# A change to a kernel

A Trainium2 kernel in raw Bass for eight cores. Each change is traced through the code before it is run; then its result is given, and at the end why.

## The inputs

From the reference program:

~~~python
kernel_name = 'mk_seq_postln_d4_jaxref_r8_7d17a3'
~~~

The reference program's inputs, by name, type and shape, before any split over the cores:

~~~text
L0_attn_x: float32 [16, 256, 128]
L0_attn_Wq: float32 [128, 128]
L0_attn_bq: float32 [128]
L0_attn_Wdown: float32 [128, 32]
L0_attn_bdown: float32 [32]
L0_attn_Wup: float32 [32, 256]
L0_attn_bup: float32 [256]
L0_attn_Wout: float32 [128, 128]
L0_attn_bout: float32 [128]
L0_ffn_wg1: float32 [128, 32]
L0_ffn_bg1: float32 [32]
L0_ffn_wg2: float32 [32, 8]
L0_ffn_w_in: float32 [8, 128, 256]
L0_ffn_w_out: float32 [8, 256, 128]
L1_attn_w_down_q: float32 [64, 128]
L1_attn_w_down_kv: float32 [64, 128]
L1_attn_w_up_q: float32 [1024, 64]
L1_attn_w_up_k: float32 [1024, 64]
L1_attn_w_up_v: float32 [1024, 64]
L1_attn_w_out: float32 [128, 1024]
L1_attn_ln_scale: float32 [128]
L1_attn_ln_bias: float32 [128]
L1_ffn_g_shared: float32 [128]
L1_ffn_W1_s: float32 [2, 128, 512]
L1_ffn_b1_s: float32 [2, 512]
L1_ffn_W2_s: float32 [2, 512, 128]
L1_ffn_b2_s: float32 [2, 128]
L1_ffn_g_routed: float32 [128]
L1_ffn_W1_r: float32 [8, 128, 512]
L1_ffn_b1_r: float32 [8, 512]
L1_ffn_W2_r: float32 [8, 512, 128]
L1_ffn_b2_r: float32 [8, 128]
L1_ffn_centroids: float32 [128, 8]
L2_attn_in_proj_w: float32 [512, 128]
L2_attn_conv_w: float32 [256, 4]
L2_attn_conv_b: float32 [256]
L2_attn_x_proj_w: float32 [40, 256]
L2_attn_dt_proj_w: float32 [256, 8]
L2_attn_dt_proj_b: float32 [256]
L2_attn_A_log: float32 [256, 16]
L2_attn_D: float32 [256]
L2_attn_out_proj_w: float32 [128, 256]
L2_ffn_shared_w1: float32 [512, 128]
L2_ffn_shared_w2: float32 [128, 512]
L2_ffn_experts_w1: float32 [8, 512, 128]
L2_ffn_experts_w2: float32 [8, 128, 512]
L2_ffn_gate_w: float32 [8, 128]
L3_attn_Wq: float32 [128, 128]
L3_attn_bq: float32 [128]
L3_attn_Wk: float32 [128, 128]
L3_attn_bk: float32 [128]
L3_attn_Wv: float32 [128, 128]
L3_attn_bv: float32 [128]
L3_attn_Wo: float32 [128, 128]
L3_attn_bo: float32 [128]
L3_ffn_w_gate: float32 [352, 128]
L3_ffn_w_up: float32 [352, 128]
L3_ffn_w_down: float32 [128, 352]
~~~

## The kernel

This version passes the check below. Parts that the changes do not touch are left out, as marked.

~~~python
from collections import namedtuple
from contextlib import ExitStack
import concourse.bass as bass
from concourse import mybir
F32, F32R, BF16 = mybir.dt.float32, mybir.dt.float32r, mybir.dt.bfloat16
ALU = mybir.AluOpType
ACT = mybir.ActivationFunctionType
AX = mybir.AxisListType
P = 128
NCORES = 8
SEQS, T, D = 16, 256, 128
S = SEQS // NCORES
NTOK = S * T
# ... lines 14 to 19 stand in the diff
class Room(ExitStack):
    def __init__(self, nc, tag, side):
        super().__init__()
        self.nc, self.tag, self.side = nc, tag, side
    def __call__(self, name, shape, dt=F32):
        return self.enter_context(self.nc.sbuf_tensor(f"{self.tag}_{name}", shape, dt, side=self.side))
class Chain:
    def __init__(self, eng, sem):
        self.eng, self.sem, self.k = eng, sem, 0
    def __call__(self, ins):
        self.k += 1
        ins.then_inc(self.sem, 1)
        self.eng.wait_ge(self.sem, self.k)
# ... lines 33 to 36 left out
class Tail:
    def __init__(self, prog, room, s, out_ps, turn_ps, gain=1):
        self.nc, self.prog, self.s, self.out_ps, self.turn_ps, self.gain = prog.nc, prog, s, out_ps, turn_ps, gain
        self.x = prog.X[:, s * KC:(s + 1) * KC, :]
        self.cols = slice(s * T, (s + 1) * T)
        def sem(name):
            return prog.semaphore(f"{room.tag}_{name}{s}")
        self.st, self.mv = room(f"stats{s}", [P, KC, 6]), room(f"meanvar{s}", [P, KC, 2])
        self.ve, self.rs = room(f"var{s}", [P, KC]), room(f"rstd{s}", [P, KC])
        self.y_ps, self.ve_done, self.rs_done, self.x_done = (sem("out_ready"), sem("var_ready"), sem("rstd_ready"),
                                                             sem("x_ready"))
        self.xt_ps, self.xh_kept = sem("xT_ready"), sem("xh_kept")
    def pe_residual(self):
        scaled = self.prog.idF if self.gain == 1 else self.prog.id2
# ... lines 51 to 68 left out
    def act(self, act):
        act.wait_ge(self.xt_ps, 1)
        act.activation(self.prog.XH[:, self.cols], self.turn_ps, ACT.Copy).then_inc(self.xh_kept, 1)
    def pe(self, pe):
        pe.wait_ge(self.x_done, 1)
# ... lines 74 to 79 stand in the diff
        self.group_sems = []
    def build(self):
        nc = self.nc
        with ExitStack() as c:
            self.X = c.enter_context(nc.sbuf_tensor("X", [P, NTILE, D], F32))
            self.XH = c.enter_context(nc.sbuf_tensor("XH", [P, NTOK], F32R))
            self.XL = c.enter_context(nc.sbuf_tensor("XL", [P, NTOK], F32R))
            self.idF = c.enter_context(nc.sbuf_tensor("idF", [P, P], F32))
# ... lines 88 to 93 stand in the diff
            def room(tag, side):
                return c.enter_context(Room(nc, tag, side))
            a0_room = room("a0", "right")
            a0_setup, a0 = self.head_attention(a0_room)
            a1_room, f0_room = room("a1", "left"), room("f0", "left")
            (a1_setup, a1_late_setup), a1 = self.latent_attention(a1_room)
            f0_setup, f0 = self.mixture(f0_room, "mlp", ACT.Gelu, 0, 2, turned=False)
            self.run(a0(self.load_x(a0_setup)), f0_setup, a1_setup, a1_late_setup)
# ... lines 102 to 106 left out
            self.run(a1(), f1_setup)
            a1_room.close()
            m2_room = room("m2", "left")
            m2_setups, m2 = self.selective_scan(m2_room)
            self.run(f1(), *m2_setups)
            f1_room.close()
            f2_room = room("f2", "right")
            f2_setup, f2 = self.mixture(f2_room, "logits", ACT.Silu, 1, 4, high_by="vector")
# ... lines 115 to 125 stand in the diff
    def run(self, main, *setups):
        nc = self.nc
        def ahead(engine):
            def programs(eng, parts=slice(None)):
                for setup in setups[parts]:
                    setup[Engines._fields.index(engine)](eng)
            return programs
        with nc.Block() as block:
            @block.sync
            def _(sp):
                main.sync(sp, ahead("sync"))
            @block.gpsimd
            def _(pool):
                main.gpsimd(pool, ahead("gpsimd"))
            @block.scalar
            def _(act):
                main.scalar(act, ahead("scalar"))
            @block.tensor
            def _(pe):
                main.tensor(pe, ahead("tensor"))
            @block.vector
            def _(dve):
                main.vector(dve, ahead("vector"))
        nc.clear_and_free_semaphores(self.group_sems)
        nc.all_engine_barrier()
        self.group_sems = []
    def keep_running(self, bank, n):
        for _ in range(n):
            self.nc.tensor.matmul(bank[:, 0:T], self.still[:, 0:P], self.still[:], start=True, stop=True)
# ... lines 155 to 157 left out
    def norm_stats(self, link, y, st, mv, ve, n, eps):
        v = self.nc.vector
        for t in range(n):
            ins = v.bn_stats(st[:, t, :], y[:, t, :])
# ... lines 162 to 164 left out
        for t in range(n):
            ins = v.bn_aggr(mv[:, t, :], st[:, t, :])
# ... lines 167 to 169 left out
    def load_x(self, first):
        nc, I = self.nc, self.ins
        xt_loaded, self.still_set = self.semaphore("xt_loaded"), self.semaphore("still_set")
# ... lines 173 to 182 left out
        def gpsimd(pool):
            pool.memset(self.still[:], 0.0).then_inc(self.still_set, 1)
            pool.memset(self.mhalf[:], -0.5)
            first.gpsimd(pool)
# ... lines 187 to 191 left out
        def vector(dve):
            first.vector(dve, 0)
            dve.wait_ge(self.x_high, 1)
            dve.tensor_tensor(self.XL[:], xt_in, self.XH[:].bitcast(F32), ALU.subtract).then_inc(self.x_low, 1)
            first.vector(dve, 1)
        return Engines(sync, gpsimd, scalar, first.tensor, vector)
    def head_attention(self, sb):
        nc, I, ps = self.nc, self.ins, self.ps
        H, DH, DL = 16, 8, 32
        SCALE = 1.0 / float(DH) ** 0.5
        def sem(name):
            return self.semaphore("a0_" + name)
        def both(make, name, *a):
            return [make(f"{name}{s}", *a) for s in range(S)]
        NW = 2 * D + DL
        NU = 3 * D
        w_in, up_in = sb("w_in", [P, NW]), sb("up_in", [DL, NU])
# ... lines 209 to 212 left out
        w_loaded, up_loaded, tables_loaded, loaded = (sem("weights_loaded"), sem("raising_loaded"), sem("tables_loaded"),
# ... lines 214 to 222 left out
        def setup_scalar(act, part):
            if part == 0:
                act.dma_start(w_in[:], I["a0_w"]).then_inc(w_loaded, 16)
            else:
                act.wait_ge(up_loaded, 16)
                act.activation(uh[:], up_in[:], ACT.Copy).then_inc(up_high, 1)
        def setup_vector(dve, part):
            if part == 0:
                dve.wait_ge(w_loaded, 16)
                dve.tensor_copy(wh[:], w_in[:]).then_inc(w_high, 1)
                dve.wait_ge(w_high, 1)
                dve.tensor_tensor(wl[:], w_in[:], wh[:].bitcast(F32), ALU.subtract).then_inc(w_low, 1)
            else:
                dve.wait_ge(up_high, 1)
                dve.tensor_tensor(ul[:], up_in[:], uh[:].bitcast(F32), ALU.subtract).then_inc(up_low, 1)
        setup = Engines(setup_sync, idle, setup_scalar, idle, setup_vector)
        def main(load):
            lat_h, lat_l = both(sb, "lat_h", [DL, T], F32R), both(sb, "lat_l", [DL, T], F32R)
            rope_t, qkv = both(sb, "rope_t", [P, 4, T]), both(sb, "qkv", [P, 3, T])
            ktok, qtok = sb("ktok", [P, NTILE, D]), sb("qtok", [P, H, DH])
# ... lines 243 to 249 stand in the diff
            vtok = [bD[n // KC][:, n % KC * P:(n % KC + 1) * P] for n in range(NTILE)]
            score = [bA[0][:, H * H:], bC[0][:, H * H:], bA[1][:, H * H:], bB[0][:, 0:H * H]]
            BY_POOL = NTILE - 1
            SUMMED_BY_PE, BLENT_BY_PE = (0, 1, 3), (0, 2)
            SHIFTED = (2, 0, 1, 3)
            q_ps, lat_ps, k_ps, v_ps = both(sem, "q_ready"), both(sem, "latent_ready"), both(sem, "k_ready"), both(sem, "v_projected")
            lat_split, lat_half = both(sem, "latent_split"), both(sem, "latent_high")
            products, qk_done = both(sem, "rope_products"), both(sem, "qk_ready")
            tok_ps, tok_kept, v_done = sem("token_major_ready"), sem("token_major_kept"), both(sem, "v_ready")
            vtok_ps = both(sem, "v_token_major_ready")
            by_pool, prod_done, s_ps = sem("pool_products_ready"), sem("qk_products_ready"), sem("scores_ready")
            shifted, exp_done, pv_done, o_ps = sem("scores_shifted"), sem("exp_done"), sem("pv_products_ready"), sem("blends_ready")
            on_done, ont_ps, ont_kept = both(sem, "normalised"), both(sem, "outT_ready"), both(sem, "outT_kept")
# ... lines 263 to 272 left out
            def gpsimd(pool, ahead):
                load.gpsimd(pool)
                for s in range(S):
                    for k in range(2):
                        pool.wait_ge(products[s], k + 1)
                        pool.tensor_tensor(qkv[s][:, k, :], rope_t[s][:, 2 * k, :], rope_t[s][:, 2 * k + 1, :],
                                           ALU.add).then_inc(qk_done[s], 1)
                n = BY_POOL
                pool.wait_ge(tok_kept, n + 1)
                pool.tensor_tensor(prod[:, n, :].rearrange("p (d h g) -> p d h g", d=DH, h=H),
                                   qtok[:].rearrange("p h d -> p d h").unsqueeze(3).broadcast_to([P, DH, H, H]),
                                   ktok[:, n, :].rearrange("p (d g) -> p d g", d=DH).unsqueeze(2).broadcast_to([P, DH, H, H]),
                                   ALU.mult).then_inc(by_pool, 1)
                ahead(pool)
                for s in range(S):
                    tail[s].pool(pool)
# ... lines 289 to 515 left out
    def mixture(self, sb, router, act_fn, n_shared, ht, rms=False, biases=False, turned=True,
                high_by="scalar"):
        nc, I, ps, tag = self.nc, self.ins, self.ps, sb.tag
        NR = 8
        NE = n_shared + NR
        H = ht * P
        NU = NE * ht
        NB = NTOK
        HP, HR = 4, 4
        small = H <= 2 * P
        RAW, WR = (4, 6) if small else (3, 3)
# ... lines 527 to 534 left out
        def sem(name):
            return self.semaphore(f"{tag}_{name}")
# ... lines 537 to 540 left out
        w_in = sb("w_in", [P, RAW, 2 * H])
# ... lines 542 to 642 left out
            def gpsimd(pool, ahead):
                def low(e):
                    pool.wait_ge(w_high, e - EARLY + 1)
                    pool.tensor_tensor(w_l[:, e % WR, :], w_in[:, e % RAW, :], w_h[:, e % WR, :].bitcast(F32),
                                       ALU.subtract).then_inc(w_low, 1)
                if rms:
                    pool.wait_ge(sse, 1)
                    pool.tensor_tensor(rs[:], ve[:], self.mhalf[:, 0:NTILE], ALU.pow).then_inc(rrs, 1)
                for e in range(NE):
                    if e + EARLY < NE:
                        low(e + EARLY)
                    r = e - n_shared
                    if acc_count(r) > 1 and 0 <= r < NR - 1:
                        pool.wait_ge(o_read, r + 1)
                        pool.wait_ge(acc_done, acc_count(r) - 1)
                        pool.tensor_tensor(acc[:], acc[:], tmp[:, r % 2, :], ALU.add).then_inc(acc_done, 1)
                    for k in range(e * ht, (e + 1) * ht):
                        ahead(pool, pieces(k))
                ahead(pool, slice(1))
                for s in range(S):
                    tail[s].pool(pool)
# ... lines 664 to 826 left out
                def wide(m):
                    return m[:].unsqueeze(2).broadcast_to([P, NTILE, NR])
# ... lines 829 to 948 left out
    def latent_attention(self, sb):
        nc, I, ps = self.nc, self.ins, self.ps
        H, DH = 16, 64
        SCALE = 1.0 / float(DH) ** 0.5
        NJ = H * DH // P
        HPC = P // DH
        HPB = 4
# ... lines 956 to 965 left out
        def sem(name):
            return self.semaphore("a1_" + name)
# ... lines 968 to 975 left out
        loaded, up_high, wd_high = sem("constants_loaded"), sem("up_high"), sem("down_high")
# ... lines 977 to 1001 left out
        def main():
# ... lines 1003 to 1005 left out
            RT, NP = 4, 6
            chunks = up_in[:].rearrange("p n (j t) -> p (n j) t", t=T)
            ot, qk = chunks[:, 0:NJ, :], chunks[:, NJ:NJ + RT, :]
# ... lines 1009 to 1039 left out
                return (g - 1, g) if 0 <= g < NG and g % 2 == 1 else ()
            def turned_at(c):
# ... lines 1042 to 1047 stand in the diff
            STATS0, NORM0, LOW0 = OUT0 + 1, OUT0 + 2, OUT0 + 3
# ... lines 1049 to 1055 stand in the diff
                for c in range(STEPS):
                    for r in range(2) if c < NG else ():
                        m = 2 * c + r
                        pool.wait_ge(rt_done, m + 1)
                        if m >= RT:
                            pool.wait_ge((qlow_done, klow_done)[r], (m - RT) // 2 + 1)
                            if r:
                                pool.wait_ge(hi_done, m - RT + 1)
                        pool.tensor_tensor(qk[:, m % RT, :], rt[:, m % RT, 0:T], rt[:, m % RT, T:2 * T], ALU.add).then_inc(add_done, 1)
                    if 1 <= c <= NG:
                        g = c - 1
# ... lines 1067 to 1072 stand in the diff
                        ahead(pool)
                tail[1].pool(pool)
            def scalar(act, ahead):
                for i in range(S):
                    act.wait_ge(hf_done, i + 1)
                    act.activation(hh[:, i * T:(i + 1) * T], hf[:, i * T:(i + 1) * T], ACT.Copy).then_inc(hh_done, 1)
                for i in range(S):
                    act.wait_ge(c_ps, i + 1)
                    act.activation(C[:, :, i * T:(i + 1) * T], ps[bLAT[i]][:].rearrange("p (r t) -> p r t", r=2),
                                   ACT.Copy).then_inc(ch_done, 1)
                def exp(n):
# ... lines 1084 to 1086 left out
                    act.activation(pt[:, n % NP, :], ps[bST[n % 2]][:], ACT.Exp, scale=SCALE).then_inc(exp_done, 1)
# ... lines 1088 to 1093 left out
                def turned(w):
# ... lines 1095 to 1101 left out
                for c in range(STEPS):
# ... lines 1103 to 1111 left out
                    if batch_at(c) is not None:
# ... lines 1113 to 1116 left out
                        act.activation(nm[:, b % 2, :], ps[bM][:, 0:T], ACT.Copy).then_inc(nm_kept, 1)
                    for i, k, half in values_at(c):
                        act.wait_ge(v_ps, values_before(i, k, half) + 1)
                        if i:
                            act.wait_ge(pv_done, (half + 1) * H // 2)
                        bank = bMISC if i else bPV[k]
                        act.activation(va[:, k, half * 8:(half + 1) * 8, 0:DH], ps[bank][:].rearrange("p (h d) -> p h d", d=DH),
# ... lines 1124 to 1129 stand in the diff
                ahead(act)
                turned(LAST_TURNS[1])
                tail[1].act(act)
            def tensor(pe, ahead):
                issued = {"values": 0, "turns": 0}
                self.keep_running(ps[bMISC], 44)
                pe.wait_ge(xn_done, 1)
                for t in range(NTILE):
# ... lines 1138 to 1147 left out
                def project(g, r):
# ... lines 1149 to 1153 left out
                    cols, col = slice(i * T, (i + 1) * T), slice(j * P, (j + 1) * P)
# ... lines 1155 to 1159 left out
                def values(i, k, half):
# ... lines 1161 to 1168 left out
                    bank = bMISC if i else bPV[k]
                    t, col = slice(i * T + k * P, i * T + (k + 1) * P), slice(half * 512, (half + 1) * 512)
# ... lines 1171 to 1294 left out
            def vector(dve, ahead):
# ... lines 1296 to 1323 left out
                def q_low(g):
                    dve.wait_ge(hi_done, 2 * g + 1)
                    v.tensor_tensor(QL[:, g % RQK, :], qk[:, 2 * g % RT, :], QH[:, g % RQK, :].bitcast(F32),
                                    ALU.subtract).then_inc(qlow_done, 1)
                def maximum(g, u):
                    n = 2 * g + u
                    dve.wait_ge(s_ps, n + 1)
                    col = u * DH + n % HPB
                    v.tensor_reduce(negm[:, n // HPB % 2, :, col:col + 1], ps[bM][:].rearrange("p (t k) -> p t k", t=KC),
                                    AX.X, ALU.max, negate=True).then_inc(max_done, 1)
                def normalise(g):
                    i, j = divmod(g, NJ)
# ... lines 1336 to 1339 left out
                    v.reciprocal(rec[:], heads[:, :, :, DH]).then_inc(rec_done, 1)
                    dve.wait_ge(rec_done, g + 1)
                    if i:
# ... lines 1343 to 1348 stand in the diff
                        for r in range(2):
                            product(c, r)
                    if 0 <= x < NG:
                        maximum(x, 0)
                    if 1 <= c <= NG:
                        q_low(c - 1)
# ... lines 1355 to 1360 stand in the diff
                    if c == STATS0:
                        tail[0].dve_stats(dve, link)
# ... lines 1363 to 1373 left out
    def selective_scan(self, sb):
        nc, I, ps = self.nc, self.ins, self.ps
        NST, KCONV, NCH = 16, 4, 2
        NB = NTOK
# ... lines 1378 to 1380 left out
        def sem(name):
            return self.semaphore("m2_" + name)
        w_in, wh, wl = sb("w_in", [P, 4 * P]), sb("wh", [P, 4 * P], F32R), sb("wl", [P, 4 * P], F32R)
        xp_w, dt_w, out_w = sb("xp_w", [P, NCH, P]), sb("dt_w", [P, NCH * P]), sb("out_w", [P, NCH, D])
        sel = sb("sel", [64, 2 * NST * P], F32R)
        cw, cvec, a_log, am = sb("cw", [P, NCH, KCONV]), sb("cvec", [P, NCH, 3]), sb("a_log", [P, NCH, NST]), sb("a", [P, NCH, NST])
        w_loaded, loaded, sel_loaded, w_high = (sem("weights_loaded"), sem("constants_loaded"), sem("selectors_loaded"),
# ... lines 1388 to 1405 left out
        def main():
            sz, xt, delta, dx, cv = (sb(n, [P, NCH, NB]) for n in ("sz", "xt", "delta", "dx", "cv"))
            bc, bc_hi, dbl = sb("bc", [64, NB], F32R), sb("bc_hi", [64, NB], F32R), sb("dbl", [P, NB])
            ab, en, rl, one, lw = (sb(n, [P, NCH, NB]) for n in ("abs", "en", "relu", "one", "log"))
# ... lines 1410 to 1428 left out
            def gpsimd(pool, ahead):
                ahead(pool)
                for q in range(NQ):
                    n = q // NCH
                    pool.wait_ge(h_done, q + 1)
                    pool.wait_ge(c_kept, n + 1)
                    if q >= RC:
                        pool.wait_ge(sum_done, q - RC + 1)
                    pool.tensor_tensor(hc[:, q % RC, :], h[:, q % RH, :], cs[:, n % 2, :], ALU.mult).then_inc(hc_done, 1)
                for s in range(S):
                    tail[s].pool(pool)
# ... lines 1440 to 1600 left out
    def window_attention(self, sb):
        nc, I, ps = self.nc, self.ins, self.ps
        W, H = 3, 16
        DH = D // H
        SCALE = 1.0 / 8.0 ** 0.5
        PAST = -1e30
        def sem(name):
            return self.semaphore("a3_" + name)
        def both(make, name, *a):
            return [make(f"{name}{s}", *a) for s in range(S)]
        w_in = sb("w_in", [P, 3 * D])
# ... lines 1612 to 1615 left out
        w_loaded, loaded, w_high = sem("weights_loaded"), sem("constants_loaded"), sem("weights_high")
        def setup_sync(sp):
            sp.dma_start(w_in[:], I["a3_w"]).then_inc(w_loaded, 16)
            rest = ((wo, "a3_wo"), (bo, "a3_bo"), (vec, "a3_vec"), (heads, "a3_heads"), (one_row, "one_row"))
# ... lines 1620 to 1632 left out
        def main():
            q = both(sb, "q", [P, T])
            prod, e, pv = both(sb, "prod", [P, W, T]), both(sb, "e", [P, W, T]), both(sb, "pv", [P, W, T])
            m, den, o, on = (both(sb, n, [P, T]) for n in ("m", "den", "o", "on"))
            rec, recw = both(sb, "rec", [P, KC, H]), both(sb, "recw", [P, KC, H, DH])
            bA, bB, bC, bD = [ps[0], ps[4]], [ps[1], ps[5]], [ps[2], ps[6]], [ps[3], ps[7]]
# ... lines 1639 to 1650 left out
            def gpsimd(pool, ahead):
                for s in range(S):
                    pool.wait_ge(qk_kept[s], 1)
                    pool.tensor_tensor(prod[s][:, 2, :], q[s][:], kp[s][:, 0:T], ALU.mult).then_inc(prod2_done[s], 1)
                for s in range(S):
                    pool.wait_ge(exp_done[s], 1)
                    pool.wait_ge(v_kept[s], 1)
                    pool.tensor_tensor(pv[s][:, 2, :], e[s][:, 2, :], vp[s][:, 0:T], ALU.mult)
                    pool.tensor_tensor(pv[s][:, 1, :], e[s][:, 1, :], vp[s][:, 1:T + 1], ALU.mult).then_inc(pv_done[s], 1)
                for s in range(S):
                    tail[s].pool(pool)
                ahead(pool)
            def scalar(act, ahead):
                for s in range(S):
                    act.wait_ge(qk_ps[s], 1)
                    act.activation(q[s][:], bA[s][:, 0:T], ACT.Identity, bias=vec[:, 0:1])
                    act.activation(kp[s][:, W - 1:], bA[s][:, T:2 * T], ACT.Identity, bias=vec[:, 1:2]).then_inc(qk_kept[s], 1)
# ... lines 1668 to 1679 stand in the diff
                    mm3(nc, bA[s][:, T:2 * T], wh[:, D:2 * D], wl[:, D:2 * D], xh, xl).then_inc(qk_ps[s], 1)
                for s in range(S):
                    xh, xl = self.XH[:, s * T:(s + 1) * T], self.XL[:, s * T:(s + 1) * T]
                    mm3(nc, bB[s][:, 0:T], wh[:, 2 * D:], wl[:, 2 * D:], xh, xl).then_inc(v_ps[s], 1)
                for s in range(S):
                    pe.wait_ge(prod_done[s], 1)
# ... lines 1686 to 1692 stand in the diff
                        mm = nc.tensor.matmul(bD[s][:, t * H:(t + 1) * H], den[s][:, t * P:(t + 1) * P], self.idF[:, 0:P:DH],
                                              start=True, stop=True)
                    mm.then_inc(dent_ps[s], 1)
                for s in range(S):
                    pe.wait_ge(rec_done[s], 1)
                    for t in range(KC):
                        mm = nc.tensor.matmul(bD[s][:, T + t * P:T + (t + 1) * P],
                                              recw[s][:, t, :, :].rearrange("p h d -> p (h d)"), self.idF[:],
# ... lines 1701 to 1711 left out
            def vector(dve, ahead):
# ... lines 1713 to 1735 left out
                for s in range(S):
                    dve.wait_ge(inverted[s], 1)
                    v.tensor_copy(recw[s][:], rec[s][:].unsqueeze(3).broadcast_to([P, KC, H, DH])).then_inc(rec_done[s], 1)
                for s in range(S):
                    dve.wait_ge(pv0_done[s], 1)
                    dve.wait_ge(pv_done[s], 1)
                    v.tensor_reduce(o[s][:], pv[s][:].rearrange("p j t -> p t j"), AX.X, ALU.add).then_inc(o_done[s], 1)
                for s in range(S):
                    dve.wait_ge(o_done[s], 1)
                    dve.wait_ge(rec_ps[s], 1)
                    v.tensor_tensor(on[s][:], o[s][:], bD[s][:, T:2 * T], ALU.mult).then_inc(on_done[s], 1)
# ... lines 1747 to 1750 left out
                ahead(dve)
            return Engines(sync, gpsimd, scalar, tensor, vector)
# ... lines 1753 to 1865 stand in the diff
                                                         both(sem, "silu_done"), both(sem, "h_done"))
            hqt_ps, hqt_kept = both(sem, "hqT_ready"), both(sem, "hqT_kept")
# ... lines 1868 to 1875 left out
            def gpsimd(pool, ahead):
                for s in range(S):
# ... lines 1878 to 1893 stand in the diff
                def silu(s, t):
                    act.wait_ge(gu_ps[s], t + 1)
                    act.activation(sl[s][:, t, :], bank[s][t][:, 0:NI], ACT.Silu).then_inc(silu_done[s], 1)
# ... lines 1897 to 1901 left out
                    silu(1, t)
# ... lines 1903 to 1919 stand in the diff
                        m = nc.tensor.transpose(bank[s][0][:, t * P:(t + 1) * P], xq[s][:, t, :], self.idF[:])
                    m.then_inc(xqt_ps[s], 1)
                def gate_up(s, t):
                    pe.wait_ge(xqt_kept[s], 1)
                    for half, w in ((0, wg), (2, wu)):
                        m = nc.tensor.matmul(bank[s][half + t][:, 0:NI], xqt[s][:, t * P:(t + 1) * P], w[:, 0:NI],
# ... lines 1926 to 1932 stand in the diff
                for t in range(KC):
                    gate_up(1, t)
                pe.wait_ge(zeros, S)
                for s in range(S):
                    pe.wait_ge(h_done[s], 1)
                    self.keep_running(bank[s][3], (55, 16)[s])
                    pe.wait_ge(q_done[s], 2)
# ... lines 1940 to 1951 left out
            def vector(dve, ahead):
                v = nc.vector
                link = Chain(dve, chain)
                def scaled(s, n):
                    def done(ins):
                        ins.then_inc(scale_done[s], 1)
# ... lines 1958 to 1972 stand in the diff
                        m = v.tensor_tensor(h[s][:, t * NI:(t + 1) * NI], bank[s][2 + t][:, 0:NI], sl[s][:, t, :], ALU.mult)
                    m.then_inc(h_done[s], 1)
                for s in range(S):
# ... lines 1976 to 1988 stand in the diff
    f = np.arange(n_t, dtype=np.float32)[:, None] * inv[None, :]
    return np.cos(f).astype(np.float32), np.sin(f).astype(np.float32)
def layout_weights(inp):
# ... lines 1992 to 1998 left out
    H, DH, DL = 16, 8, 32
    swap = np.arange(D).reshape(H, 2, DH // 2)[:, ::-1, :].reshape(-1)
    wq, wd = f["L0_attn_Wq"], f["L0_attn_Wdown"]
# ... lines 2002 to 2015 left out
    sign = np.where(np.arange(D) % DH < DH // 2, -1, 1).astype(np.float32)
# ... lines 2017 to 2073 left out
    wd = cat([f["L3_ffn_w_down"], np.zeros((D, 384 - 352), np.float32)], 1)
# ... lines 2075 to 2088 left out
    ins = {k[3:]: nc.dram_tensor(k, v.shape, mybir.dt.from_np(v.dtype), kind="ExternalInput").ap()
           for k, v in arrays[0].items()}
# ... lines 2091 to 2094 left out
~~~

## The check

Each version is built for the chip and then run in the instruction-level simulator with its race detector on. The run must end, and the outputs must be finite and agree with the reference within bounds. A version can fail by a data race, a semaphore race, a deadlock, NaN or inf, wrong values, a read of memory that it has not written, or a refusal by the build. The simulator fills memory that was never written with NaN and refuses most reads of bytes that still belong to an earlier tile.

## Change 1, to the kernel above

~~~diff
--- before.py
+++ after.py
@@ -14,6 +14,8 @@
 KC = T // P
 NTILE = NTOK // P
 LN_EPS = 1e-5
+NI = 352
+WIDE = (NI + P - 1) // P * P
 Engines = namedtuple("Engines", "sync gpsimd scalar tensor vector")
 def idle(eng):
     pass
@@ -74,6 +76,48 @@
         for t in range(KC):
             m = self.nc.tensor.transpose(self.turn_ps[:, t * P:(t + 1) * P], self.x[:, t, :], self.prog.idF[:])
         m.then_inc(self.xt_ps, 1)
+class Fp4:
+    BL = 16
+    MAGIC = 1.5 * 2.0 ** 22
+    SPLIT = 2.0 ** 22 + 1.0
+    BELOW = 1.0 - 2.0 ** -24
+    def __init__(self, nc, room, tag, n):
+        self.nc = nc
+        self.ab, self.v, self.u, self.w, self.r, self.sg, self.ss = (
+            room(f"{name}{tag}", [P, n]) for name in ("abs", "scaled", "upper", "rest", "code", "sign", "signscale"))
+        self.am, self.sc, self.rsc = (room(f"{name}{tag}", [P, n // self.BL]) for name in ("absmax", "scale", "rscale"))
+    def wide(self, t, N):
+        return t[:, 0:N // self.BL].unsqueeze(2).broadcast_to([P, N // self.BL, self.BL])
+    def blocks(self, t):
+        return t.rearrange("p (b k) -> p b k", k=self.BL)
+    def act_sign(self, act, src, N, done):
+        act.activation(self.ab[:, 0:N], src, ACT.Abs).then_inc(done, 1)
+        act.activation(self.sg[:, 0:N], src, ACT.Sign).then_inc(done, 1)
+    def pool_signed_scale(self, pool, N, done):
+        pool.tensor_tensor(self.blocks(self.ss[:, 0:N]), self.blocks(self.sg[:, 0:N]), self.wide(self.sc, N),
+                           ALU.mult).then_inc(done, 1)
+    def dve_scale(self, link, src, N, scale_done):
+        v, B = self.nc.vector, N // self.BL
+        link(v.tensor_reduce(self.am[:, 0:B], self.blocks(src), AX.X, ALU.max, apply_absolute_value=True))
+        link(v.tensor_scalar(self.sc[:, 0:B], self.am[:, 0:B], 1.0 / 6.0, 1e-12, ALU.mult, ALU.max))
+        scale_done(v.reciprocal(self.rsc[:, 0:B], self.sc[:, 0:B]))
+    def dve_scaled(self, link, N):
+        v = self.nc.vector
+        v_, u_ = self.v[:, 0:N], self.u[:, 0:N]
+        link(v.tensor_tensor(self.blocks(v_), self.blocks(self.ab[:, 0:N]), self.wide(self.rsc, N), ALU.mult))
+        link(v.tensor_scalar(u_, v_, self.BELOW, 1.0, ALU.mult, ALU.max))
+    def dve_parts(self, link, N):
+        v = self.nc.vector
+        v.tensor_scalar(self.r[:, 0:N], self.v[:, 0:N], self.BELOW, self.MAGIC, ALU.mult, ALU.add)
+        link(v.scalar_tensor_tensor(self.w[:, 0:N], self.u[:, 0:N], self.SPLIT, self.u[:, 0:N], ALU.mult, ALU.subtract))
+    def dve_sum(self, link, N):
+        v = self.nc.vector
+        u_, w_, r_ = self.u[:, 0:N], self.w[:, 0:N], self.r[:, 0:N]
+        link(v.scalar_tensor_tensor(w_, u_, self.SPLIT, w_, ALU.mult, ALU.subtract))
+        link(v.scalar_tensor_tensor(r_, r_, self.MAGIC + 1.0, w_, ALU.min, ALU.add))
+    def dve_rounded(self, out, N, view=lambda t: t):
+        return self.nc.vector.scalar_tensor_tensor(out, view(self.r[:, 0:N]), self.MAGIC + 1.0, view(self.ss[:, 0:N]),
+                                                   ALU.subtract, ALU.mult)
 class Program:
     def __init__(self, nc, ins, out):
         self.nc, self.ins, self.out = nc, ins, out
@@ -88,6 +132,7 @@
             self.id2 = c.enter_context(nc.sbuf_tensor("id2", [P, P], F32))
             self.mhalf = c.enter_context(nc.sbuf_tensor("mhalf", [P, 8], F32))
             self.still = c.enter_context(nc.sbuf_tensor("still", [P, T], BF16))
+            self.wq = c.enter_context(nc.sbuf_tensor("wq", [P, 3 * WIDE], F32))
             self.pad = c.enter_context(nc.sbuf_tensor("pad", [P, 1], F32))
             self.ps = [c.enter_context(nc.psum_tensor(f"bank{i}", [P, 512], F32)) for i in range(8)]
             self.out_done = [nc.alloc_semaphore(name=f"out_done{s}") for s in range(S)]
@@ -115,11 +160,11 @@
             self.run(m2(), f2_setup)
             m2_room.close()
             f3_room, a3_room = room("f3", "left"), room("a3", "left")
-            f3_setups, f3 = self.fp4_mlp(f3_room)
+            f3_turns, f3 = self.fp4_mlp(f3_room)
             a3_setup, a3 = self.window_attention(a3_room)
-            self.run(f2(), a3_setup, *f3_setups)
+            self.run(f2(), a3_setup)
             f2_room.close()
-            self.run(a3())
+            self.run(a3(), f3_turns())
             a3_room.close()
             self.run(f3())
             f3_room.close()
@@ -243,7 +288,8 @@
             prod = sb("prod", [P, NTILE, H * H * DH])
             s_, mx, pe_ = sb("s", [P, NTILE, H, H]), sb("mx", [P, NTILE, H]), sb("p", [P, NTILE, H, H])
             den, rec = sb("den", [P, NTILE, H]), sb("rec", [P, NTILE, H])
-            on, ot = sb("on", [P, NTILE, H, DH]), both(sb, "ot", [P, T])
+            on = rope_t[1][:, 0:2, :].rearrange("p k (n h d) -> p (k n) h d", h=H, d=DH)
+            ot = both(sb, "ot", [P, T])
             bA, bB, bC, bD = ([ps[4 * s + n] for s in range(S)] for n in range(4))
             tail = [Tail(self, sb, s, bD[s][:, 0:T], bD[s][:, T:2 * T]) for s in range(S)]
             tok = [(bA, bC)[n % KC][n // KC] for n in range(NTILE)]
@@ -1042,6 +1088,14 @@
                 g = c - SCORE_LAG - 5
                 return g // 2 if 0 <= g < NG - 2 and g % 2 == 0 else None
             LAST_TURNS = (NG // 2 - 2, NG // 2 - 1)
+            fw, fw_in = Fp4(nc, sb, "w", WIDE), sb("fw_in", [P, 3 * WIDE])
+            fw_loaded, fw_sign, fw_scale, fw_scaled, fw_signscale, fw_rounded, fw_chain = (
+                sem("mlp_loaded"), sem("mlp_sign"), sem("mlp_scale"), sem("mlp_scaled"), sem("mlp_signscale"), sem("mlp_rounded"),
+                sem("mlp_chain"))
+            PIECES = 5
+            SIGN_AT, SIGNSCALE_AT = (2, 7, 11), (5, 9, 15)
+            def third(k):
+                return slice(k * WIDE, (k + 1) * WIDE)
             def projected_early(c):
                 return c < NG and c > 0 and len(weighed_at(c - 1)) > 0
             OUT0 = NJ + SCORE_LAG + 4
@@ -1049,7 +1103,9 @@
             def values_before(i, k, half):
                 return i * 2 * KC + half * KC + k
             def sync(sp, ahead):
+                sp.dma_start(fw_in[:], I["f3_w"]).then_inc(fw_loaded, 16)
                 ahead(sp)
+                sp.wait_ge(fw_loaded, 16)
             def gpsimd(pool, ahead):
                 pool.wait_ge(ve_done, 1)
                 pool.tensor_tensor(rs[:], ve[:], self.mhalf[:, 0:NTILE], ALU.pow).then_inc(rs_done, 1)
@@ -1067,6 +1123,13 @@
                         pool.wait_ge(hi_done, 2 * g + 2)
                         pool.tensor_tensor(KL[:, g % RQK, :], qk[:, (2 * g + 1) % RT, :], KH[:, g % RQK, :].bitcast(F32),
                                            ALU.subtract).then_inc(klow_done, 1)
+                    if c in SIGNSCALE_AT:
+                        k = SIGNSCALE_AT.index(c)
+                        pool.wait_ge(fw_sign, 2 * k + 2)
+                        pool.wait_ge(fw_scale, k + 1)
+                        if k:
+                            pool.wait_ge(fw_rounded, k)
+                        fw.pool_signed_scale(pool, WIDE, fw_signscale)
                     if c == STATS0:
                         tail[0].pool(pool)
                     if c == NG:
@@ -1124,6 +1187,13 @@
                                        ACT.Copy).then_inc(v_kept, 1)
                     if turned_at(c) is not None:
                         turned(turned_at(c))
+                    if c in SIGN_AT:
+                        k = SIGN_AT.index(c)
+                        act.wait_ge(fw_loaded, 16)
+                        if k:
+                            act.wait_ge(fw_scaled, k)
+                            act.wait_ge(fw_signscale, k)
+                        fw.act_sign(act, fw_in[:, third(k)], WIDE, fw_sign)
                     if c == LOW0:
                         tail[0].act(act)
                 turned(LAST_TURNS[0])
@@ -1343,6 +1413,28 @@
                         dve.wait_ge(ot_ps, j // 2 + 1)
                     v.tensor_tensor(o[:, :, HPC * j:HPC * (j + 1), :], heads[:, :, :, 0:DH],
                                     rec[:].unsqueeze(3).broadcast_to([P, KC, HPC, DH]), ALU.mult).then_inc(on_done, 1)
+                fw_link = Chain(dve, fw_chain)
+                def quantise(n):
+                    k, part = divmod(n, PIECES)
+                    def scaled(ins):
+                        ins.then_inc(fw_scale, 1)
+                        dve.wait_ge(fw_scale, k + 1)
+                    if part == 0:
+                        dve.wait_ge(fw_loaded, 16)
+                        if k:
+                            dve.wait_ge(fw_signscale, k)
+                        fw.dve_scale(fw_link, fw_in[:, third(k)], WIDE, scaled)
+                    if part == 1:
+                        dve.wait_ge(fw_sign, 2 * k + 1)
+                        fw.dve_scaled(fw_link, WIDE)
+                        dve.sem_inc(fw_scaled, 1)
+                    if part == 2:
+                        fw.dve_parts(fw_link, WIDE)
+                    if part == 3:
+                        fw.dve_sum(fw_link, WIDE)
+                    if part == 4:
+                        dve.wait_ge(fw_signscale, k + 1)
+                        fw.dve_rounded(self.wq[:, third(k)], WIDE).then_inc(fw_rounded, 1)
                 for c in range(STEPS):
                     x = c - MAX_LAG
                     if c < NG and not projected_early(c):
@@ -1355,6 +1447,8 @@
                     if 0 <= x < NG:
                         maximum(x, 1)
                     for n, y in enumerate(weighed_at(c)):
+                        if y < 3 * PIECES:
+                            quantise(y)
                         normalise(y)
                         if projected_early(c + 1):
                             product(c + 1, n)
@@ -1668,12 +1762,11 @@
                 for s in range(S):
                     act.wait_ge(v_ps[s], 1)
                     act.activation(vp[s][:, W - 1:], bB[s][:, 0:T], ACT.Identity, bias=vec[:, 2:3]).then_inc(v_kept[s], 1)
+                ahead(act)
                 for s in range(S):
                     act.wait_ge(shifted[s], 1)
                     act.activation(e[s][:], e[s][:], ACT.Exp, scale=SCALE).then_inc(exp_done[s], 1)
-                ahead(act)
             def tensor(pe, ahead):
-                ahead(pe)
                 for s in range(S):
                     xh, xl = self.XH[:, s * T:(s + 1) * T], self.XL[:, s * T:(s + 1) * T]
                     mm3(nc, bA[s][:, 0:T], wh[:, 0:D], wl[:, 0:D], xh, xl)
@@ -1686,7 +1779,8 @@
                     nc.tensor.matmul(bC[s][:], heads[:], prod[s][:, 0:2, :].rearrange("p j t -> p (j t)"), start=True, stop=True)
                     pe.wait_ge(prod2_done[s], 1)
                     nc.tensor.matmul(bA[s][:, 0:T], heads[:], prod[s][:, 2, :], start=True, stop=True).then_inc(s_ps[s], 1)
-                self.keep_running(bD[0], 26)
+                ahead(pe)
+                self.keep_running(bD[0], 14)
                 for s in range(S):
                     pe.wait_ge(den_done[s], 1)
                     for t in range(KC):
@@ -1753,113 +1847,40 @@
         return setup, main
     def fp4_mlp(self, sb):
         nc, I, ps = self.nc, self.ins, self.ps
-        BL = 16
-        NI = 352
-        NCH = (NI + P - 1) // P
-        NIP = NCH * P
+        NCH = WIDE // P
+        NIP = WIDE
         NH = KC * NI
         NX = KC * D
-        NWQ = 3 * NIP // S
-        assert NWQ <= NH and NI % BL == 0
-        MAGIC = 1.5 * 2.0 ** 22
-        SPLIT = 2.0 ** 22 + 1.0
-        BELOW = 1.0 - 2.0 ** -24
         def sem(name):
             return self.semaphore("f3_" + name)
         def both(make, name, *a):
             return [make(f"{name}{s}", *a) for s in range(S)]
-        def wide(t, N):
-            return t[:, 0:N // BL].unsqueeze(2).broadcast_to([P, N // BL, BL])
-        def split16(t):
-            return t.rearrange("p (b k) -> p b k", k=BL)
-        ab, v_, u_, w_, r_, sg, ss_ = (both(sb, n, [P, NH]) for n in ("abs", "scaled", "upper", "rest", "code", "sign",
-                                                                      "signscale"))
-        am, sc, rsc = (both(sb, n, [P, NH // BL]) for n in ("absmax", "scale", "rscale"))
-        w_in, wq = sb("w_in", [P, 3 * NIP]), sb("wq", [P, 3 * NIP])
-        loaded, w_chain = sem("weights_loaded"), sem("weights_chain")
-        w_sign, w_scale, w_signscale = both(sem, "weights_sign"), both(sem, "weights_scale"), both(sem, "weights_signscale")
-        def sign(act, s, src, N, done):
-            act.activation(ab[s][:, 0:N], src, ACT.Abs).then_inc(done[s], 1)
-            act.activation(sg[s][:, 0:N], src, ACT.Sign).then_inc(done[s], 1)
-        def signed_scale(pool, s, N, signs, scales, done):
-            pool.wait_ge(*signs)
-            pool.wait_ge(*scales)
-            pool.tensor_tensor(split16(ss_[s][:, 0:N]), split16(sg[s][:, 0:N]), wide(sc[s], N), ALU.mult).then_inc(done[s], 1)
-        def code_scale(link, s, src, N, scale_done):
-            v = nc.vector
-            link(v.tensor_reduce(am[s][:, 0:N // BL], split16(src), AX.X, ALU.max, apply_absolute_value=True))
-            link(v.tensor_scalar(sc[s][:, 0:N // BL], am[s][:, 0:N // BL], 1.0 / 6.0, 1e-12, ALU.mult, ALU.max))
-            scale_done(v.reciprocal(rsc[s][:, 0:N // BL], sc[s][:, 0:N // BL]))
-        def code_scaled(link, s, N):
-            v = nc.vector
-            v_s, u_s = v_[s][:, 0:N], u_[s][:, 0:N]
-            link(v.tensor_tensor(split16(v_s), split16(ab[s][:, 0:N]), wide(rsc[s], N), ALU.mult))
-            link(v.tensor_scalar(u_s, v_s, BELOW, 1.0, ALU.mult, ALU.max))
-        def code_parts(link, s, N):
-            v = nc.vector
-            v.tensor_scalar(r_[s][:, 0:N], v_[s][:, 0:N], BELOW, MAGIC, ALU.mult, ALU.add)
-            link(v.scalar_tensor_tensor(w_[s][:, 0:N], u_[s][:, 0:N], SPLIT, u_[s][:, 0:N], ALU.mult, ALU.subtract))
-        def code_sum(link, s, N):
-            v = nc.vector
-            u_s, w_s, r_s = u_[s][:, 0:N], w_[s][:, 0:N], r_[s][:, 0:N]
-            link(v.scalar_tensor_tensor(w_s, u_s, SPLIT, w_s, ALU.mult, ALU.subtract))
-            return v.scalar_tensor_tensor(r_s, r_s, MAGIC + 1.0, w_s, ALU.min, ALU.add)
-        def rounded(s, out, N, view=lambda t: t):
-            return nc.vector.scalar_tensor_tensor(out, view(r_[s][:, 0:N]), MAGIC + 1.0, view(ss_[s][:, 0:N]),
-                                                  ALU.subtract, ALU.mult)
-        w_link = Chain(nc.vector, w_chain)
-        def half(s):
-            return slice(s * NWQ, (s + 1) * NWQ)
-        def load_weights(sp):
-            sp.dma_start(w_in[:], I["f3_w"]).then_inc(loaded, 16)
-        def weights_sign(s):
+        wg, wu, wd = sb("wg", [P, NIP]), sb("wu", [P, NIP]), sb("wd", [P, NCH, D])
+        def turn_weights():
+            turned, kept = sem("weightsT_ready"), sem("weightsT_kept")
+            banks = ps[7], ps[3], ps[7]
             def scalar(act):
-                act.wait_ge(loaded, 16)
-                sign(act, s, w_in[:, half(s)], NWQ, w_sign)
-            return scalar
-        def weights_signed_scale(s):
-            def gpsimd(pool):
-                signed_scale(pool, s, NWQ, (w_sign[s], 2), (w_scale[s], 1), w_signscale)
-            return gpsimd
-        def weights_scale(s):
-            def vector(dve):
-                def scale_done(ins):
-                    ins.then_inc(w_scale[s], 1)
-                    dve.wait_ge(w_scale[s], 1)
-                dve.wait_ge(loaded, 16)
-                code_scale(w_link, s, w_in[:, half(s)], NWQ, scale_done)
-            return vector
-        def weights_scaled(s):
-            def vector(dve):
-                dve.wait_ge(w_sign[s], 1)
-                code_scaled(w_link, s, NWQ)
-            return vector
-        def weights_parts(s):
-            def vector(dve):
-                code_parts(w_link, s, NWQ)
-            return vector
-        def weights_sum(s):
-            def vector(dve):
-                w_link(code_sum(w_link, s, NWQ))
-            return vector
-        def weights_rounded(s):
-            def vector(dve):
-                dve.wait_ge(w_signscale[s], 1)
-                rounded(s, wq[:, half(s)], NWQ)
-            return vector
-        setups = []
-        for s in range(S):
-            setups += [Engines(idle if s else load_weights, weights_signed_scale(s), weights_sign(s), idle, weights_scale(s))]
-            setups += [Engines(idle, idle, idle, idle, piece(s))
-                       for piece in (weights_scaled, weights_parts, weights_sum, weights_rounded)]
+                for k, (dst, bank) in enumerate(zip((wg[:], wu[:], wd[:].rearrange("p c d -> p (c d)")), banks)):
+                    act.wait_ge(turned, k + 1)
+                    act.activation(dst, bank[:, 0:NIP], ACT.Copy).then_inc(kept, 1)
+            def tensor(pe):
+                for k, bank in enumerate(banks):
+                    if bank in banks[:k]:
+                        pe.wait_ge(kept, banks.index(bank) + 1)
+                    for j in range(NCH):
+                        m = nc.tensor.transpose(bank[:, j * P:(j + 1) * P],
+                                                self.wq[:, (k * NCH + j) * P:(k * NCH + j + 1) * P], self.idF[:])
+                    m.then_inc(turned, 1)
+                pe.wait_ge(kept, 2)
+            return Engines(idle, idle, scalar, tensor, idle)
         def main():
-            wg, wu, wd = sb("wg", [P, NIP]), sb("wu", [P, NIP]), sb("wd", [P, NCH, D])
+            fp4 = [Fp4(nc, sb, s, NH) for s in range(S)]
             xq, xqt = both(sb, "xq", [P, KC, D]), both(sb, "xqt", [P, T])
             sl, h, hq = both(sb, "silu", [P, KC, NI]), both(sb, "h", [P, NH]), both(sb, "hq", [P, KC, NIP])
             hqt = both(sb, "hqt", [P, NCH, T])
             bank = [ps[0:4], ps[4:8]]
             tail = [Tail(self, sb, s, bank[s][2][:, 0:T], None) for s in range(S)]
-            w_t, w_kept, zeros = sem("weightsT_ready"), sem("weightsT_kept"), sem("zeros")
+            zeros = sem("zeros")
             sign_done, scale_done, ss_done, q_done = (both(sem, "sign_done"), both(sem, "scale_done"), both(sem, "signscale_done"),
                                                       both(sem, "quantised"))
             xqt_ps, xqt_kept, gu_ps, silu_done, h_done = (both(sem, "xqT_ready"), both(sem, "xqT_kept"), both(sem, "gate_up_ready"),
@@ -1878,16 +1899,14 @@
                     pool.memset(hq[s][:, :, NI:], 0.0).then_inc(zeros, 1)
                 for n, N in ((1, NX), (2, NH)):
                     for s in range(S):
-                        signed_scale(pool, s, N, (sign_done[s], 2 * n), (scale_done[s], n), ss_done)
+                        pool.wait_ge(sign_done[s], 2 * n)
+                        pool.wait_ge(scale_done[s], n)
+                        fp4[s].pool_signed_scale(pool, N, ss_done[s])
                 for s in range(S):
                     tail[s].pool(pool)
             def scalar(act, ahead):
                 for s in range(S):
-                    sign(act, s, self.X[:, s * KC:(s + 1) * KC, :].rearrange("p c d -> p (c d)"), NX, sign_done)
-                act.wait_ge(w_t, 1)
-                act.activation(wg[:], ps[1][:, 0:NIP], ACT.Copy)
-                act.activation(wu[:], ps[2][:, 0:NIP], ACT.Copy)
-                act.activation(wd[:], ps[3][:, 0:NIP].rearrange("p (c d) -> p c d", c=NCH), ACT.Copy).then_inc(w_kept, 1)
+                    fp4[s].act_sign(act, self.X[:, s * KC:(s + 1) * KC, :].rearrange("p c d -> p (c d)"), NX, sign_done[s])
                 def input_turned(s):
                     act.wait_ge(xqt_ps[s], 1)
                     act.activation(xqt[s][:], bank[s][0][:, 0:T], ACT.Copy).then_inc(xqt_kept[s], 1)
@@ -1903,17 +1922,12 @@
                 for s in range(S):
                     act.wait_ge(ss_done[s], 1)
                     act.wait_ge(h_done[s], 1)
-                    sign(act, s, h[s][:], NH, sign_done)
+                    fp4[s].act_sign(act, h[s][:], NH, sign_done[s])
                 for s in range(S):
                     act.wait_ge(hqt_ps[s], 1)
                     act.activation(hqt[s][:, 0:2, :], bank[s][0][:].rearrange("p (c t) -> p c t", c=2), ACT.Copy)
                     act.activation(hqt[s][:, 2, :], bank[s][1][:, 0:T], ACT.Copy).then_inc(hqt_kept[s], 1)
             def tensor(pe, ahead):
-                for k in range(3):
-                    for j in range(NCH):
-                        col = slice((k * NCH + j) * P, (k * NCH + j + 1) * P)
-                        m = nc.tensor.transpose(ps[k + 1][:, j * P:(j + 1) * P], wq[:, col], self.idF[:])
-                m.then_inc(w_t, 1)
                 def turn_input(s):
                     pe.wait_ge(q_done[s], 1)
                     for t in range(KC):
@@ -1926,7 +1940,6 @@
                                              start=True, stop=True)
                     m.then_inc(gu_ps[s], 1)
                 turn_input(0)
-                pe.wait_ge(w_kept, 1)
                 gate_up(0, 0)
                 turn_input(1)
                 gate_up(0, 1)
@@ -1958,15 +1971,15 @@
                         dve.wait_ge(scale_done[s], n)
                     return done
                 def code(s, src, N, n):
-                    code_scale(link, s, src, N, scaled(s, n))
+                    fp4[s].dve_scale(link, src, N, scaled(s, n))
                     dve.wait_ge(sign_done[s], 2 * n - 1)
-                    code_scaled(link, s, N)
-                    code_parts(link, s, N)
-                    link(code_sum(link, s, N))
+                    fp4[s].dve_scaled(link, N)
+                    fp4[s].dve_parts(link, N)
+                    fp4[s].dve_sum(link, N)
                 for s in range(S):
                     code(s, self.X[:, s * KC:(s + 1) * KC, :].rearrange("p c d -> p (c d)"), NX, 1)
                     dve.wait_ge(ss_done[s], 1)
-                    rounded(s, xq[s][:].rearrange("p c d -> p (c d)"), NX).then_inc(q_done[s], 1)
+                    fp4[s].dve_rounded(xq[s][:].rearrange("p c d -> p (c d)"), NX).then_inc(q_done[s], 1)
                 for s in range(S):
                     for t in range(KC):
                         dve.wait_ge(silu_done[s], t + 1)
@@ -1976,13 +1989,13 @@
                     dve.wait_ge(h_done[s], 1)
                     code(s, h[s][:], NH, 2)
                     dve.wait_ge(ss_done[s], 2)
-                    rounded(s, hq[s][:, :, 0:NI], NH, lambda t: t.rearrange("p (c n) -> p c n", c=KC)).then_inc(q_done[s], 1)
+                    fp4[s].dve_rounded(hq[s][:, :, 0:NI], NH, lambda t: t.rearrange("p (c n) -> p c n", c=KC)).then_inc(q_done[s], 1)
                 for s in range(S):
                     tail[s].dve_stats(dve, link)
                 for s in range(S):
                     tail[s].dve_norm(dve)
             return Engines(sync, gpsimd, scalar, tensor, vector)
-        return setups, main
+        return turn_weights, main
 def _rope_table(n_t, dim):
     import numpy as np
     inv = (1.0 / (10000.0 ** (np.arange(0, dim, 2, dtype=np.float32) / np.float32(dim)))).astype(np.float32)
~~~

### Trace

1. The hunks in order.
 - Constants `NI = 352`, `WIDE = 384`.
 - New class `Fp4`: seven `[P, n]` and three `[P, n/16]` buffers, plus its methods.
 - Persistent `self.wq` `[P, 1152]` F32.
 - `f2` loses the f3 setups; `a3` gains `f3_turns()`.
 - a0: `on` becomes a view of `rope_t[1][:, 0:2, :]`.
 - a1: buffers `fw` and `fw_in`, seven semaphores, an SP load, pool pieces at c = 5, 9, 15, ACT pieces at c = 2, 7, 11, and DVE `quantise(y)` for y < 15.
 - a3: `ahead(act)` now precedes the exps, `ahead(pe)` follows the scores, and `keep_running` drops to 14.
 - f3: quantiser code removed; `turn_weights` uses ps[7], ps[3], ps[7]; `w_t`/`w_kept` go away.

2. `Fp4` shapes. With n = 384 there are 24 blocks of 16, so `wide` gives [P, 24, 16], matching `blocks`. In f3, n = NH = 704 gives 44 blocks, and NX = 256 gives 16. The arithmetic in `dve_parts`, `dve_sum` and `dve_rounded` is the removed code with names changed. The final `link(...)` moved inside `dve_sum`, and f3's `code` accordingly calls it without another link. All operands are SBUF, legal for pool, ACT and DVE.

3. Order inside one third on DVE. `am`, then `sc`, are each linked. `rsc` increments `fw_scale` and DVE waits k+1. `v` and `u` are linked. In `dve_parts` the write of `r` is not linked, but the write of `w` behind it is. Is `r` complete when `dve_sum` reads it? The Trainium skill's PSUM page calls the VectorE queue strict FIFO, so the linked `w` finishing covers `r`; `dve_sum` also links another instruction before touching `r`. `dve_rounded` reads a linked `r`. That is ordered.

4. Reuse across thirds, k = 1.
 - `ab`: ACT rewrites it after `act.wait_ge(fw_scaled, k)`. `dve.sem_inc(fw_scaled, 1)` is a sequencer instruction, which the skill's PSUM page warns is no completion signal. Before it, though, both instructions of `dve_scaled` carry an increment that DVE waited on, so the read of `ab` is over. The warning does not bite.
 - `sg`: read by the pool, and ACT waits `fw_signscale` >= 1.
 - `sc`: DVE rewrites it after `fw_signscale` >= 1.
 - `ss`: the pool rewrites it after `fw_rounded` >= 1, which is attached to the reading instruction.
 - `fw_in` is only read after `fw_loaded` 16.
 For k = 2 the values are 2, 2, 2 and 2, one increment per third. Each reuse is covered.

5. Semaphore values. `fw_sign` rises twice per third, both times from ACT: Abs to 2k+1, Sign to 2k+2. DVE waits 2k+1 for `ab`, the pool 2k+2 for `sg`. The next third's increments cannot arrive before `fw_scaled` and `fw_signscale` reach k+1. `fw_scaled`, `fw_scale`, `fw_rounded` and `fw_chain` come only from DVE, and `fw_signscale` only from the pool. No wait can be met by the wrong increment.

6. Is every piece issued? NJ = 1024/128 = 8. `weighed_at` yields (g-1, g) for odd g < NG. The definition of NG is left out; two sequences of 8 make 16, so y runs 0..15 once each and pieces 0..14 all run. The thirds cover columns 0..1151 of `wq`.

7. Deadlock in a1. Let the first weighing be at step C0, pairs two steps apart; the offset in `weighed_at` is not printed. DVE pieces land as follows: y = 0, 1 at C0; 4, 5 at C0+4; 6 at C0+6; 9 at C0+8; 10, 11 at C0+10; 14 at C0+14.
 - Pool 5 needs `fw_scale` 1, from C0.
 - ACT 7 needs `fw_scaled` 1 (C0) and pool 5.
 - Pool 9 needs C0+4 and ACT 7.
 - ACT 11 needs C0+6 and pool 9.
 - Pool 15 needs C0+10.
 - In return, DVE C0 needs ACT 2; C0+4 needs pool 5; C0+6 needs ACT 7; C0+8 needs pool 9; C0+10 needs ACT 11; C0+14 needs pool 15.
 With C0 = 5 the producers sit at 5, 9, 11, 15 and the consumers at 9, 11, 13, 15, 19: all forward. C0 = 4 also fits.

8. Could C0 be much larger? `turned_at` has lag SCORE_LAG + 5 for an even g and must follow the weighing of g+1. That bounds C0 by about SCORE_LAG + 5. SCORE_LAG itself is not printed, so this stays a risk. The chosen steps fit C0 of 4 or 5 closely. At an equal step, the pool's waits stand after its `add_done` work for that step, and DVE's `quantise(0)` precedes `normalise(0)`; no printed line closes a cycle.

9. The a0 view. `rope_t[1][:, 0:2, :]` is 2 x 256 contiguous floats; (n h d) = 2 x 16 x 8, so the view is [P, 4, 16, 8], as before. Could the pool still be reading slots 0 and 1 when `on` is written? The pool's add with k = 0 reads them and increments `qk_done[1]`. The turned q and k feed the products, scores, exps and blends that `on` needs. The consumers of `qk_done` are left out, but likely the chain to `on` passes behind them. Closed as far as printed.

10. Turning in a3. PE transposes to ps[7], then ps[3], waits `kept` 1, reuses ps[7], then waits `kept` 2. `keep_running(bD[0])` writes ps[3], whose copy is the second: covered. The den transposes for s = 1 write bD[1] = ps[7], while the third copy (`kept` 3) is never awaited. Is that a bank conflict? `den_done[1]` needs the exps, and ACT issues them after `ahead(act)`. ACT is strict FIFO, so a completed exp implies the third copy is complete. The writer of `den` lies in left-out lines, but a denominator must read `e` after `exp_done`. That closes it.

11. Can a3 stall? ACT inside `ahead` waits `turned`; PE reaches it after `prod_done` and `prod2_done`, which need `qk_kept`, issued earlier on ACT. The transposes need no exp. PE's `kept` waits need only ACT copies. There is no cycle. No printed earlier a3 matmul uses bD.

12. f3. `wg`, `wu` and `wd` are now written in the a3 run, and the all-engine barrier separates them from f3. `gate_up` still waits `xqt_kept` before reusing bank 0, so losing `w_kept` leaves nothing open. `wq` is read in a3 and written in a1, two barriers apart and under the same persistent name. `turn_weights` runs as an argument of `run`, so its semaphores join that group.

13. Lifetimes and space. The new a1 buffers are created in `main()`, by which time f0's room is gone. `fp4` in f3 is created after `a3_room.close()`, which keeps the left stack's order. a1 gains 7*1536 + 3*96 + 4608 = 15,648 bytes, and every phase gains 4608, less 2048 in a0. Totals cannot be formed from the printed lines.

14. Weighing. No certain fault was found. The riskiest accesses are the PE write of ps[7] after only `kept` 2, closed by the exps following `ahead(act)`, and the interleaving in step 7, which fits the plausible lag. What remains open is SCORE_LAG and SBUF space. The forecast is a pass.

Verdict before the run: it passes the check (chance of passing: 79 in 100).

### Result

The version passed the check. It also gave the right result on a Trainium2 chip.

## Why change 1 passed

A near version failed with a data race:

~~~text
PsumBankConflict: PSUM bank conflict (core 0): Activation READ(bank3) and the earlier PE WRITE(bank3) both use PSUM bank 3, partitions 0-31, and nothing orders them: the earlier instruction is PE instruction #1841 and engine Activation is only synchronized with PE instructions through #1827.
Prior Instruction I-5799 :  PE Matmult out=[dt.float32@bank3_set:[[512, 128], [1, 256]]] in=[dt.bfloat16@still_set:[[256, 128], [1, 256]], dt.bfloat16@still_set:[[256, 128], [1, 128]]] start_tensor_calc=True stop_tensor_calc=True tile_size=(128, 128) tile_position=(0, 0) 
[cut]
~~~

From that version to this one:

~~~diff
--- before.py
+++ after.py
@@ -1859,5 +1859,5 @@
         def turn_weights():
             turned, kept = sem("weightsT_ready"), sem("weightsT_kept")
-            banks = ps[3], ps[7], ps[3]
+            banks = ps[7], ps[3], ps[7]
             def scalar(act):
                 for k, (dst, bank) in enumerate(zip((wg[:], wu[:], wd[:].rearrange("p c d -> p (c d)")), banks)):
@@ -1872,4 +1872,5 @@
                                                 self.wq[:, (k * NCH + j) * P:(k * NCH + j + 1) * P], self.idF[:])
                     m.then_inc(turned, 1)
+                pe.wait_ge(kept, 2)
             return Engines(idle, idle, scalar, tensor, idle)
         def main():
~~~

The riskiest point is the hand-over of PSUM bank 3. In the a3 run ACT copies the turned weights out of bank 3, and `self.keep_running(bD[0], 14)` then writes `bD[0]`, which is `ps[3]`.

The deciding rule is in the Trainium skill's PSUM page: two engines on one bank and quadrant need an order. The message enforces the same.

In the near version `banks = ps[3], ps[7], ps[3]` puts the third transposes and their copy in bank 3, and PE waits for no later `kept`. The message names a PE matmul from `still_set` to `bank3_set` and an unordered Activation read of bank 3. Activation is synchronized through #1827, and #1841 is 14 later, which fits the last of the 14 `keep_running` matmuls if #1827 is the last transpose that ACT waited for. The read's instruction is cut, but it is the third copy: in the a3 run ACT reads bank 3 only in the first and third copies, and PE waits `kept` 1 for the first.

The passing version puts the second copy in bank 3, and `pe.wait_ge(kept, 2)` covers it. The third copy reads `ps[7]`. PE writes that bank again only for s = 1, after `den_done[1]`. ACT issues the exps after `ahead(act)`, so they complete behind the copy; the writer of `den` is left out. Either hunk alone is not run.

The trace in hindsight. The forecast was right, and step 10 decided it. Steps 12 and 13 contain false words.

Step 12: "two barriers apart". The printed runs after a1, up to the read, are f1, m2, f2 and a3, so four calls of `nc.all_engine_barrier()` in `run` lie between.

Step 13: "every phase gains 4608". The f2 and a3 runs drop the old f3 buffers: 14*2816 + 6*176 + 2*4608 = 49,696 bytes go, 4608 for `wq` and 4608 for `wg`, `wu`, `wd` come, a net loss of 40,480. The f3 run loses 4608.

Steps 6 to 8 leaned on an unprinted lag and on NG, step 9 on unseen `qk_done` waits, step 10 on the unseen writer of `den`. The pass settles the deadlock and space doubts for this build, and the chip run gave the right result.

To carry over. When transposes are moved into another phase's PSUM banks, check for each bank's last ACT copy which wait holds the next PE write to that bank, filler matmuls such as `keep_running` included.
